# A change to a kernel

A Trainium2 kernel in raw Bass. Each change is traced through the code before it is run; then its result is given, and at the end why.

## The inputs

The reference program's inputs, by name, type and shape:

~~~text
L0_attn_x: float32 [4, 1024, 128]
L0_attn_norm_w: float32 [128]
L0_attn_Wq: float32 [128, 128]
L0_attn_Wk: float32 [128, 128]
L0_attn_Wv: float32 [128, 128]
L0_attn_Wo: float32 [128, 128]
L0_attn_Wu: float32 [128, 128]
L0_ffn_ln1_g: float32 [128]
L0_ffn_ln1_b: float32 [128]
L0_ffn_w_qkv: float32 [128, 384]
L0_ffn_b_qkv: float32 [384]
L0_ffn_w_o: float32 [128, 128]
L0_ffn_b_o: float32 [128]
L0_ffn_ln2_g: float32 [128]
L0_ffn_ln2_b: float32 [128]
L0_ffn_gate_w: float32 [128, 8]
L0_ffn_gate_b: float32 [8]
L0_ffn_W1: float32 [8, 128, 512]
L0_ffn_b1: float32 [8, 512]
L0_ffn_W2: float32 [8, 512, 128]
L0_ffn_b2: float32 [8, 128]
~~~

## The kernel

This version passes the check below. Parts that the changes do not touch are left out, as marked.

~~~python
import concourse.bass as bass
from concourse import mybir
from contextlib import ExitStack
FP32 = mybir.dt.float32
BF16 = mybir.dt.bfloat16
I32 = mybir.dt.int32
U32 = mybir.dt.uint32
ALU = mybir.AluOpType
ACT = mybir.ActivationFunctionType
X_AXIS = mybir.AxisListType.X
B, T, D = 4, 1024, 128
P = 128
TILES = T // P
H, DK = 16, 8
SEG = 32
NSEG = T // SEG
TSEG = P // SEG
EXPERTS, DFF = 8, 512
FC = DFF // P
HALF = T // 2
HT = TILES // 2
PVW = H * DK * DK
ZW = H * DK
EPS_LN, EPS_RMS = 1e-5, 1e-6
ATT_SCALE = float(DK) ** -0.5
GATE_SCALE = float(D) ** -0.5
MASKED = -1e30
SCORE_BANKS = 3
RING = 4
RSQRT_MAGIC = 0x5F3759DF
Q_PARTS = (0, 0, 0, 1, 1, 2)
K_PARTS = (0, 1, 2, 0, 1, 0)
QK_ROWS = DK * len(Q_PARTS)
SC_ROWS = QK_ROWS + 3
PAIRS = H // 2
BUFS = 4
HW = DK * DK + DK
STC = H * HW // 4
HSTEP = 2 * HALF // (H // 2)
UNITS = B * PAIRS
MAXIMA = 2 * TILES
(SCORES, WEIGH, SUMMED, SUMS, MAXIMUM, SPLIT, TURN, LOAD_PAIR, LOAD_ROWS, VALUES) = (
    "scores", "weigh", "summed", "sums", "maximum", "split", "turn", "load_pair", "load_rows", "values")
(SCALED, NORMED, PROJECTED, PRODUCTS, MEANS, SEGMENTS, WEIGHTS, GATES, PREFIX0, PREFIX1, STATES, RETRIEVE0, RETRIEVE1,
 NUMERATOR, RETRIEVED, AVERAGED, DIVIDED, OUTPUT) = (
    "scaled", "normed", "projected", "products", "means", "segments", "weights", "gates", "prefix0", "prefix1",
    "states", "retrieve0", "retrieve1", "numerator", "retrieved", "averaged", "divided", "output")
NORMS, TURN_X, QUERIES, KEYS, VALUE, CUT, WRITE_PARTS, LOAD_X = (
    "norms", "turn_x", "queries", "keys", "value", "cut", "write_parts", "load_x")
(SHIFT, TURN_ON, MIX, NORM2, TURN_Z, LOGITS, TOP, PICK, TURN_EW, BIAS2, HIDDEN, EXPERT, LOAD_EXPERT) = (
    "shift", "turn_on", "mix", "norm2", "turn_z", "logits", "top", "pick", "turn_ew", "bias2", "hidden", "expert",
    "load_expert")
LOAD_FINAL, SILU, DIVIDE, FINAL, STORE = "load_final", "silu", "divide", "final", "store"
SETUP, UNIT = "setup", "unit"
READER = {SETUP: "D", MAXIMUM: "D", TURN: "A", SUMS: "D", TURN_X: "D", QUERIES: "D", KEYS: "D", VALUE: "D",
          NORMED: "A", PROJECTED: "D", MEANS: "D", SEGMENTS: "D", GATES: "A", PREFIX0: "D", PREFIX1: "D", STATES: "D",
          RETRIEVE0: "D", RETRIEVE1: "D", DIVIDED: "A", OUTPUT: "D",
          TURN_ON: "A", MIX: "D", TURN_Z: "D", LOGITS: "D", TURN_EW: "A", BIAS2: "D", HIDDEN: "A", EXPERT: "D"}
DOUBLE = (MAXIMUM, PREFIX0, PREFIX1, RETRIEVE0, RETRIEVE1, TURN_ON, MIX, TURN_Z, TURN_EW, BIAS2, HIDDEN)
FREED = {SETUP: "bank_read", MAXIMUM: "max_read", TURN: "mrows_ready", SUMS: "on_ready", TURN_X: "hT_ready",
         QUERIES: "qkf_ready", KEYS: "qkf_ready", VALUE: "v_ready", NORMED: "xT_ready", PROJECTED: "qkmin_ready",
         MEANS: "um_ready", SEGMENTS: "sc_ready", GATES: "gT_ready", PREFIX0: "prefix_read", PREFIX1: "prod_ready",
         STATES: "state_ready", RETRIEVE0: "retrieve_read", RETRIEVE1: "prodr_ready", DIVIDED: "linT_ready",
         OUTPUT: "xout_ready", TURN_ON: "onT_ready", MIX: "x2_ready", TURN_Z: "h2T_ready", LOGITS: "logit_ready",
         TURN_EW: "ewT_ready", BIAS2: "acc_begun", HIDDEN: "hid_ready", EXPERT: "acc_step"}
SCORES_AT = tuple((s - 1.0, s - 0.5) for s in range(8))
WEIGH_AT = tuple(s + 0.3 for s in range(8))
MAXIMA_AT = tuple(0.1 + 0.35 * m for m in range(16))
PAIR_AT = ((LOAD_PAIR, 0.0), (VALUES, 1.0), (SPLIT, 5.65), (TURN, 6.3), (LOAD_ROWS, 6.31))
SUMMED_AT = 7.31
SUMS_AT = 8.6
LINEAR_AT = ((SCALED, -0.6), (NORMED, 0.4), (PROJECTED, 1.2), (PRODUCTS, 1.21), (MEANS, 2.2), (SEGMENTS, 3.2),
             (WEIGHTS, 3.7), (PREFIX0, 4.2), (GATES, 4.6), (PREFIX1, 5.0), (NUMERATOR, 5.01), (STATES, 5.4),
             (RETRIEVE0, 6.0), (RETRIEVE1, 6.7), (RETRIEVED, 6.71), (AVERAGED, 8.7), (DIVIDED, 9.7), (OUTPUT, 10.7))
ROUTE_AT = ((SHIFT, 0, 0.0), (TURN_ON, 0, 1.4), (MIX, 0, 2.4)) + tuple((NORM2, n, 2.9 + 0.5 * n) for n in range(8)) + (
    (TURN_Z, 0, 7.4), (LOGITS, 0, 8.4), (TOP, 0, 9.0), (TOP, 1, 9.5), (PICK, 0, 10.5), (TURN_EW, 0, 11.5),
    (BIAS2, 0, 12.5))
EXPERTS_AT = tuple(10.0 + 53.5 * n / 64 for n in range(64))
EXPERT_LOAD = 0.3
FINAL_AT = ((LOAD_FINAL, 0, 0.0), (SILU, 0, 3.5)) + tuple((DIVIDE, n, 4.5 + 0.7 * n) for n in range(8)) + (
    (FINAL, 0, 11.0), (STORE, 0, 13.0))
NORMS_AT = tuple(0.5 + 0.7 * n for n in range(11))
AHEAD_AT = ((TURN_X, 8.5), (QUERIES, 9.5), (CUT, 9.51), (KEYS, 10.2), (CUT, 10.21), (VALUE, 11.5), (WRITE_PARTS, 11.0),
            (WRITE_PARTS, 11.8))
AHEAD_HALVES = (16.0, 32.0)
def expert_tokens(b):
    e0 = b * EXPERTS
    for c in range(FC):
        yield (HIDDEN, e0, c)
    for e in range(EXPERTS):
        for q in range(FC):
            yield (EXPERT, e0 + e, q)
            if e + 1 < EXPERTS:
                yield (HIDDEN, e0 + e + 1, q)
def head():
    for j in range(4):
        yield (SETUP, 0, j)
    yield (UNIT, 0, 0)
    for hp in range(2):
        for n in range(len(NORMS_AT)):
            yield (NORMS, hp, n)
        yield (LOAD_X, hp + 1, 0)
        yield (TURN_X, hp, 0)
        yield (QUERIES, hp, 0)
        yield (CUT, 0, hp)
        yield (KEYS, hp, 0)
        yield (CUT, 1, hp)
        yield (VALUE, hp, 0)
        yield (WRITE_PARTS, 0, hp)
        yield (WRITE_PARTS, 1, hp)
        yield (UNIT, 0, 0)
    yield (VALUES, 0, 0)
    yield (LOAD_PAIR, 0, 0)
    yield (LOAD_PAIR, 1, 0)
    for m in range(MAXIMA):
        yield (MAXIMUM, 0, m)
    yield (SPLIT, 0, 0)
    yield (TURN, 0, 0)
    yield (LOAD_ROWS, 0, 0)
    yield (LOAD_EXPERT, 0, 0)
    yield (LOAD_EXPERT, 1, 0)
def placed():
    for u in range(UNITS + PAIRS):
        yield 8 * u, (UNIT, u, 0)
    for u in range(UNITS):
        at = 8 * u
        for s in range(TILES):
            for half in range(2):
                yield at + SCORES_AT[s][half], (SCORES, TILES * u + s, half)
            yield at + WEIGH_AT[s], (WEIGH, TILES * u + s, 0)
        yield at + SUMMED_AT, (SUMMED, u, 0)
        yield at + SUMS_AT, (SUMS, u, 0)
        if u + 1 < UNITS:
            for m in range(MAXIMA):
                yield at + MAXIMA_AT[m], (MAXIMUM, u + 1, m)
        for stage, step in PAIR_AT:
            pair = u + (2 if stage == LOAD_PAIR else 1)
            if pair < UNITS:
                yield at + step, (stage, pair, 0)
    for v in range(UNITS):
        for stage, step in LINEAR_AT:
            yield 8 * (v + PAIRS) + step, (stage, v, 0)
    for b in range(B):
        after, over = 64 * (b + 1), 64 * (b + 2)
        for stage, j, step in ROUTE_AT:
            yield after + step, (stage, b, j)
        for (stage, e, j), step in zip(expert_tokens(b), EXPERTS_AT):
            yield after + step, (stage, e, j)
            if stage == EXPERT and j == FC - 1 and e + 2 < B * EXPERTS:
                yield after + step + EXPERT_LOAD, (LOAD_EXPERT, e + 2, 0)
        for stage, j, step in FINAL_AT:
            yield over + step, (stage, b, j)
        if b:
            for half in range(2):
                hp = 2 * b + half
                at = 64 * (b - 1) + AHEAD_HALVES[half]
                for n, step in enumerate(NORMS_AT):
                    yield at + step, (NORMS, hp, n)
                if hp + 1 < 2 * B:
                    yield at + NORMS_AT[-1] + 0.01, (LOAD_X, hp + 1, 0)
                seen = {}
                for stage, step in AHEAD_AT:
                    w = seen.get(stage, 0)
                    seen[stage] = w + 1
                    yield at + step, ((stage, w, hp) if stage in (CUT, WRITE_PARTS) else (stage, hp, 0))
PLAN = tuple(head()) + tuple(token for _, token in sorted(placed(), key=lambda at: at[0]))
def allotted(plan):
    count, last, at, out = {}, {}, 0, []
    for stage, i, j in plan:
        if stage in READER:
# ... lines 171 to 175 left out
            for bank in range(first, first + width):
                if bank in last:
                    key, n = last[bank]
                    waits[key] = max(n, waits.get(key, 0))
            key = FREED[stage]
            count[key] = count.get(key, 0) + 1
            for bank in range(first, first + width):
                last[bank] = (key, count[key])
            out.append((first, tuple(sorted(waits.items()))))
            at = first + width
    return out
JOBS = allotted(PLAN)
class Ring:
    def __init__(self, banks, freed):
        self.banks, self.freed, self.n = banks, freed, 0
    def start(self, pe):
        first, waits = JOBS[self.n]
        for key, count in waits:
            pe.wait_ge(self.freed[key], count)
        self.n += 1
        return self.banks[:, first * HALF:]
class Taker:
    def __init__(self, banks, full):
        self.banks, self.full, self.n, self.k = banks, full, 0, 0
    def skip(self):
        self.n += 1
    def take(self, engine):
        self.k += 1
        engine.wait_ge(self.full, self.k)
        self.n += 1
        return self.banks[:, JOBS[self.n - 1][0] * HALF:]
def program(nc, x, norm_w, Wq, Wk, Wv, Wo, Wu, ln1_g, ln1_b, w_qkv, b_qkv, w_o, b_o,
            ln2_g, ln2_b, gate_w, gate_b, W1, b1, W2, b2, out):
    with ExitStack() as ctx:
        def sb(name, shape, dt=FP32):
            return ctx.enter_context(nc.sbuf_tensor(name, shape, dt))
        def sem(name):
            return ctx.enter_context(nc.semaphore(name))
# ... lines 214 to 244 left out
        mv_2 = sb("mv_2", [P, TILES, 2])
        var_2 = sb("var_2", [P, TILES])
        rs_2 = sb("rs_2", [P, TILES])
        var3 = sb("var3", [P, 3, HT])
        rs3 = sb("rs3", [P, 3, HT])
        r13 = sb("r13", [P, HT])
        rtmp = sb("rtmp", [P, 2 * HT])
        rtmp2 = sb("rtmp2", [P, 2 * HT])
        xh = sb("xh", [P, HT, D])
        hT = sb("hT", [P, HALF])
        qk_f = sb("qk_f", [P, 2, HALF])
        qk_r = sb("qk_r", [P, HALF])
        parts = sb("parts", [P, 2, 3, HALF], BF16)
        xs_all = sb("xs_all", [P, 3, TILES, D])
        rms_all = sb("rms_all", [P, B * TILES])
        v_all = sb("v_all", [P, 2, 2 * PAIRS, HT, 2 * DK])
        s_all = sb("s_all", [P, 2, TILES, D])
        acc = sb("acc", [P, 2, TILES, D])
        xsr = sb("xsr", [P, D])
        xT = sb("xT", [P, P])
        xnT = sb("xnT", [P, P])
        qk_min = sb("qk_min", [P, 2 * D])
        qk_pos = sb("qk_pos", [P, 2 * D])
        qk_exp = sb("qk_exp", [P, 2 * D])
        pqk = sb("pqk", [P, 2 * D])
        v_t = sb("v_t", [P, D])
        pv = sb("pv", [P, H, HW])
        u_both = sb("u_both", [P, 2, D])
        um = sb("um", [P, D])
        mT = sb("mT", [P, NSEG])
        msum = sb("msum", [P, TSEG])
        sc = sb("sc", [P, NSEG + 1])
        mx1 = sb("mx1", [P, 1])
        nb1 = sb("nb1", [P, 1])
        eg = sb("eg", [P, NSEG + 1])
        egsum = sb("egsum", [P, 1])
        egr = sb("egr", [P, 1])
        gates = sb("gates", [P, 4, NSEG])
        gate_cur = sb("gate_cur", [P, 1])
        gT = sb("gT", [P, P])
        state = sb("state", [P, 4, HW])
        prod = sb("prod", [P, PVW])
        prodz = sb("prodz", [P, ZW])
# ... lines 288 to 309 left out
        on = sb("on", [P, TILES, D])
# ... lines 311 to 328 left out
        psum = ctx.enter_context(nc.psum_tensor("psum", [P, 8, HALF], FP32))
# ... lines 330 to 332 left out
        scratch = nc.dram_tensor("qk_parts", (2, B * H, QK_ROWS, T), BF16, kind="Internal").ap()
        ld_w = sem("ld_w")
        pool_const = sem("pool_const")
        pool_step = sem("pool_step")
        dve_step = sem("dve_step")
        full_d = sem("full_d")
        full_a = sem("full_a")
        freed = {key: sem(key) for key in sorted(set(FREED.values()))}
        x_loaded = sem("x_loaded")
        x_used = sem("x_used")
        xh_ready = sem("xh_ready")
        parts_step = sem("parts_step")
        parts_ready = [sem(f"parts_ready{i}") for i in range(2)]
        parts_out = [sem(f"parts_out{i}") for i in range(2)]
        pair_loaded = [sem(f"pair_loaded{i}") for i in range(BUFS)]
        vbuf_ready = sem("vbuf_ready")
        mparts_ready = sem("mparts_ready")
        mrows_loaded = sem("mrows_loaded")
        score_full = sem("score_full")
        exp_done = sem("exp_done")
        e_used = sem("e_used")
        o_out = sem("o_out")
        xs_ready = sem("xs_ready")
        qkexp_ready = sem("qkexp_ready")
        pq_ready = sem("pq_ready")
        pv_ready = sem("pv_ready")
        mT_ready = sem("mT_ready")
        u_ready = sem("u_ready")
        nb_ready = sem("nb_ready")
        eg_ready = sem("eg_ready")
        gates_ready = sem("gates_ready")
        tree_step = sem("tree_step")
        num_ready = sem("num_ready")
        hret_ready = sem("hret_ready")
        lin_ready = sem("lin_ready")
        s_ready = sem("s_ready")
        z2_ready = sem("z2_ready")
        tdiff_ready = sem("tdiff_ready")
        texp_ready = sem("texp_ready")
        ew_ready = sem("ew_ready")
        xs_done = sem("xs_done")
        x2_begun = sem("x2_begun")
        w_loaded = [sem(f"w_loaded{i}") for i in range(2)]
        sg_exp = sem("sg_exp")
        sg_ready = sem("sg_ready")
# ... lines 378 to 386 left out
        N_LOADS = 20
        def row(v):
            return v.rearrange("(a n) -> a n", a=1)
        def need(engine, semaphore, value):
            if value > 0:
                engine.wait_ge(semaphore, value)
        def flat(t):
            return t.rearrange("p a n -> p (a n)")
        def by_head(t, h0=0, n=H):
            return t[:, h0 * DK:(h0 + n) * DK].rearrange("p (h k) -> p h k", k=DK)
        block = ctx.enter_context(nc.Block())
        @block.sync
        def _(sp):
            PARTS = (Q_PARTS, K_PARTS)
            WRITES = 16 * len(Q_PARTS)
            def write_parts(w, hp):
                sp.wait_ge(parts_ready[w], hp + 1)
                b, half = hp // 2, hp % 2
                for slot, part in enumerate(PARTS[w]):
                    sp.dma_start(scratch[w, b * H:(b + 1) * H, slot * DK:(slot + 1) * DK, half * HALF:(half + 1) * HALF],
                                 parts[:, w, part, :]).then_inc(parts_out[w], 16)
            def load_pair(pi):
                r = pi % BUFS
                for w in range(2):
                    sp.wait_ge(parts_out[w], 2 * WRITES * (pi // PAIRS + 1))
                need(sp, o_out, pi - 3)
                for w, buf in enumerate((qs[r], ks[r])):
                    for hd in range(2):
                        sp.dma_start(buf[64 * hd:64 * hd + QK_ROWS, :], scratch[w, pi * 2 + hd])\
                            .then_inc(pair_loaded[r], 16)
            def load_rows(pi):
                sp.wait_ge(freed["mrows_ready"], pi + 1)
                for hd in range(2):
                    sp.dma_start(qs[pi % BUFS][64 * hd + QK_ROWS:64 * hd + SC_ROWS, :],
                                 mrows[3 * TILES * hd:3 * TILES * (hd + 1), :]).then_inc(mrows_loaded, 16)
            def load_expert(ei):
                need(sp, freed["acc_step"], FC * (ei - 1))
                sp.dma_start(w1_buf[ei % 2][:, :], w1_dram[ei % EXPERTS]).then_inc(w_loaded[ei % 2], 16)
                sp.dma_start(w2_buf[ei % 2][:, :, :], w2_dram[ei % EXPERTS]).then_inc(w_loaded[ei % 2], 16)
# ... lines 426 to 439 left out
            for stage, i, j in PLAN:
                if stage == LOAD_X:
                    sp.wait_ge(x_used, i)
                    sp.dma_start(xin[:, :, :], x_halves[i]).then_inc(x_loaded, 16)
                elif stage == WRITE_PARTS:
                    write_parts(i, j)
                elif stage == LOAD_PAIR:
                    load_pair(i)
                elif stage == LOAD_ROWS:
                    load_rows(i)
                elif stage == LOAD_EXPERT:
                    load_expert(i)
                elif stage == LOAD_FINAL:
                    need(sp, stored, 16 * i)
                    sp.dma_start(fin[:, :, :], x_dram[i]).then_inc(fin_loaded, 16)
                elif stage == STORE:
                    sp.wait_ge(fin_done, i + 1)
                    sp.dma_start(out_dram[i], fin[:, :, :]).then_inc(stored, 16)
            sp.wait_ge(stored, 16 * B)
        @block.gpsimd
        def _(pool):
            step = 0
            def link(ins):
                nonlocal step
                step += 1
                ins.then_inc(pool_step, 1)
                pool.wait_ge(pool_step, step)
# ... lines 467 to 502 left out
            def values(pi):
                pool.wait_ge(freed["v_ready"], 2 * (pi // PAIRS) + 2)
                need(pool, o_out, pi - 1)
                for half in range(2):
                    ins = pool.tensor_copy(
                        vbuf[pi % 2][:, half * HT:(half + 1) * HT, :, 0:DK],
                        v_all[:, half, pi % (2 * PAIRS), :, :].rearrange("p t (h d) -> p t h d", d=DK))
                ins.then_inc(vbuf_ready, 1)
            def rounded(dst, src):
                return pool.tensor_tensor(dst, src, zero_col[:, :].broadcast_to([P, HALF]), ALU.add)
            def cut(w, hp):
                pool.wait_ge(freed["qkf_ready"], 2 * hp + w + 1)
                need(pool, parts_out[w], hp * 16 * len(Q_PARTS))
                at = 3 * (2 * hp + w)
                rounded(parts[:, w, 0, :], qk_f[:, w, :]).then_inc(parts_step, 1)
                pool.wait_ge(parts_step, at + 1)
                pool.tensor_tensor(qk_r[:, :], qk_f[:, w, :], parts[:, w, 0, :], ALU.subtract).then_inc(parts_step, 1)
                pool.wait_ge(parts_step, at + 2)
                rounded(parts[:, w, 1, :], qk_r[:, :]).then_inc(parts_step, 1)
                pool.wait_ge(parts_step, at + 3)
                pool.tensor_tensor(parts[:, w, 2, :], qk_r[:, :], parts[:, w, 1, :], ALU.subtract)\
                    .then_inc(parts_ready[w], 1)
            def products(v):
                pool.wait_ge(qkexp_ready, v + 1)
                pool.tensor_tensor(pqk[:, :], qk_exp[:, :], qk_pos[:, :], ALU.add).then_inc(pq_ready, 1)
                pool.wait_ge(pq_ready, v + 1)
                keys = pqk[:, D:2 * D].rearrange("p (h k) -> p h k", k=DK)
                vals = v_t[:, :].rearrange("p (h v) -> p h v", v=DK)
                pool.tensor_tensor(pv[:, :, 0:DK * DK].rearrange("p h (k v) -> p h k v", k=DK),
                                   keys.unsqueeze(3).broadcast_to([P, H, DK, DK]),
                                   vals.unsqueeze(2).broadcast_to([P, H, DK, DK]), ALU.mult)
                pool.tensor_copy(pv[:, :, DK * DK:HW], keys).then_inc(pv_ready, 1)
            def sum_keys(dst, src, at):
                s4 = src[:, :].rearrange("p (h k v) -> p h k v", k=DK, v=DK)
                pool.tensor_tensor(tree[:, :, :, :], s4[:, :, 0:4, :], s4[:, :, 4:8, :], ALU.add).then_inc(tree_step, 1)
                pool.wait_ge(tree_step, at + 1)
                pool.tensor_tensor(tree2[:, :, :, :], tree[:, :, 0:2, :], tree[:, :, 2:4, :], ALU.add)\
                    .then_inc(tree_step, 1)
                pool.wait_ge(tree_step, at + 2)
                return pool.tensor_tensor(dst[:, :].rearrange("p (h v) -> p h v", v=DK),
                                          tree2[:, :, 0, :], tree2[:, :, 1, :], ALU.add)
            def final(b):
                pool.wait_ge(sg_ready, TILES * (b + 1))
                pool.tensor_tensor(sg_e[:, :, :], acc[:, b % 2], sg_e[:, :, :], ALU.mult).then_inc(fin_step, 1)
                pool.wait_ge(fin_step, b * 2 + 1)
                pool.wait_ge(s_ready, TILES * (b + 1))
                pool.tensor_tensor(sg_e[:, :, :], sg_e[:, :, :], s_all[:, b % 2], ALU.mult).then_inc(fin_step, 1)
                pool.wait_ge(fin_step, b * 2 + 2)
                pool.wait_ge(fin_loaded, b * 16 + 16)
                pool.tensor_tensor(fin[:, :, :], fin[:, :, :], sg_e[:, :, :], ALU.add).then_inc(fin_done, 1)
            for stage, i, j in PLAN:
                if stage == VALUES:
                    values(i)
                elif stage == CUT:
                    cut(i, j)
                elif stage == PRODUCTS:
                    products(i)
                elif stage == NUMERATOR:
                    pool.wait_ge(freed["prod_ready"], i + 1)
                    sum_keys(num, prod, 4 * i).then_inc(num_ready, 1)
                elif stage == RETRIEVED:
                    pool.wait_ge(freed["prodr_ready"], i + 1)
                    sum_keys(hret, prodr, 4 * i + 2).then_inc(hret_ready, 1)
                elif stage == SHIFT:
                    need(pool, freed["acc_begun"], i)
                    need(pool, xs_done, 2 * i + 2)
                    pool.tensor_tensor(x2[:, :, :], xs_all[:, i % 3], bo_all[:, :].unsqueeze(1)
                                       .broadcast_to([P, TILES, D]), ALU.add).then_inc(x2_begun, 1)
                elif stage == FINAL:
                    final(i)
        @block.scalar
        def _(act):
            job = Taker(ring, full_a)
            act.wait_ge(pool_const, 2)
            def exps(g, half):
                need(act, e_used, g - 1)
                for hd in range(2):
                    n = 4 * g + 2 * half + hd
                    act.wait_ge(score_full, n + 1)
                    act.activation(ebuf[:, g % 2, 2 * half + hd, :], score[n % SCORE_BANKS][:, :], ACT.Exp,
                                   scale=ATT_SCALE).then_inc(exp_done, 1)
            for stage, i, j in PLAN:
                if READER.get(stage) == "D":
                    job.skip()
                if stage == SCORES:
                    exps(i, j)
                elif stage == SUMMED:
                    act.wait_ge(e_used, (i + 1) * TILES)
                    need(act, freed["on_ready"], i)
                    act.activation(ot[:, :], o_ps[:, :], ACT.Copy).then_inc(o_out, 1)
                elif stage == TURN:
                    bank = job.take(act)
                    need(act, mrows_loaded, 32 * i)
                    act.activation(mrows[:, :], bank[0:2 * 3 * TILES, 0:P], ACT.Copy).then_inc(freed["mrows_ready"], 1)
                elif stage == HIDDEN:
                    bank = job.take(act)
                    e = i % EXPERTS
                    act.activation(hid[i % 2][:, :, j, :], bank[:, 0:2 * HALF].rearrange("p (a n) -> p a n", a=2), ACT.Relu,
                                   bias=b1_cols[:, e * FC + j:e * FC + j + 1]).then_inc(freed["hid_ready"], 1)
                elif stage == NORMED:
                    bank = job.take(act)
                    act.activation(xT[:, :], bank[:, 0:P], ACT.Copy)
                    act.activation(xnT[:, :], bank[:, P:2 * P], ACT.Copy, scale=nw_col).then_inc(freed["xT_ready"], 1)
                elif stage == PROJECTED:
                    act.wait_ge(freed["qkmin_ready"], i + 1)
                    act.activation(qk_exp[:, :], qk_min[:, :], ACT.Exp).then_inc(qkexp_ready, 1)
                elif stage == SEGMENTS:
                    act.wait_ge(nb_ready, i + 1)
                    act.activation(eg[:, :], sc[:, :], ACT.Exp, bias=nb1[:, 0:1], scale=GATE_SCALE,
                                   accum_out=egsum[:, 0:1]).then_inc(eg_ready, 1)
                elif stage == GATES:
                    bank = job.take(act)
                    act.activation(gT[:, :], bank[:, 0:P], ACT.Copy).then_inc(freed["gT_ready"], 1)
                elif stage == DIVIDED:
                    bank = job.take(act)
                    act.activation(linT[:, :], bank[:, 0:P], ACT.Copy).then_inc(freed["linT_ready"], 1)
                elif stage == TURN_ON:
                    bank = job.take(act)
                    act.activation(onT[:, :], bank[:, 0:T], ACT.Copy).then_inc(freed["onT_ready"], 1)
                elif stage == TOP and j == 0:
                    act.wait_ge(tdiff_ready, i + 1)
                    act.activation(texp[:, :], tdiff[:, :], ACT.Exp).then_inc(texp_ready, 1)
                elif stage == TURN_EW:
                    bank = job.take(act)
                    act.activation(ewT[:, :], bank[0:EXPERTS, 0:T], ACT.Copy).then_inc(freed["ewT_ready"], 1)
                elif stage == SILU:
                    act.wait_ge(freed["acc_step"], FC * EXPERTS * (i + 1))
                    need(act, fin_done, i)
                    act.activation(sg_e[:, :, :], acc[:, i % 2], ACT.Exp, scale=-1.0).then_inc(sg_exp, 1)
        @block.vector
        def _(dve):
            chain = [0]
            job = Taker(ring, full_d)
            def link(ins):
                chain[0] += 1
                ins.then_inc(dve_step, 1)
                dve.wait_ge(dve_step, chain[0])
            def done():
                link(nc.vector.memset(rtmp2[:, 0:1], 0.0))
            def end_chain():
                done()
                dve.sem_clear(dve_step)
                chain[0] = 0
            def rsqrt_start(dst, src):
                a = rtmp[:, 0:dst.shape[-1]]
                link(nc.vector.tensor_scalar(a.bitcast(I32), src.bitcast(I32), 1, None, ALU.arith_shift_right))
                link(nc.vector.tensor_scalar(dst.bitcast(I32), a.bitcast(I32), -1, RSQRT_MAGIC, ALU.mult, ALU.add))
            def rsqrt_step(dst, src):
                c = rtmp2[:, 0:dst.shape[-1]]
                link(nc.vector.tensor_tensor(c, dst, dst, ALU.mult))
                link(nc.vector.tensor_tensor(c, c, src, ALU.mult))
                link(nc.vector.tensor_scalar(c, c, -0.5, 1.5, ALU.mult, ALU.add))
                link(nc.vector.tensor_tensor(dst, dst, c, ALU.mult))
            outer, both = rs3[:, 0, :], rs3[:, 1:3, :].rearrange("p a t -> p (a t)")
            outer_var, both_var = var3[:, 0, :], var3[:, 1:3, :].rearrange("p a t -> p (a t)")
            def norms(hp, n):
# ... lines 659 to 664 left out
                elif n == 1:
                    for t in range(HT):
                        ins = nc.vector.bn_aggr(mv[:, t, :], bn6[:, t, :])
                    link(ins)
                    link(nc.vector.tensor_scalar(outer_var, mv[:, :, 1], EPS_LN, None, ALU.add))
                    rsqrt_start(outer, outer_var)
                elif n in (2, 3, 4):
                    rsqrt_step(outer, outer_var)
                elif n == 5:
                    link(nc.vector.tensor_tensor(outer_var, mv[:, :, 1], outer, ALU.mult))
                    link(nc.vector.tensor_tensor(outer_var, outer_var, outer, ALU.mult))
                    nc.vector.tensor_scalar(var3[:, 1, :], outer_var, EPS_RMS, None, ALU.add)
                    link(nc.vector.tensor_scalar(var3[:, 2, :], outer_var, EPS_LN, None, ALU.add))
                    rsqrt_start(both, both_var)
                elif n == 6:
# ... lines 680 to 696 left out
            def times_queries(dst, bank, h0):
                return nc.vector.tensor_tensor(
                    dst[:, h0 * 64:(h0 + 8) * 64].rearrange("p (h k v) -> p h k v", k=DK, v=DK),
                    bank[:, 0:2 * HALF].rearrange("p (h x) -> p h x", x=HSTEP)[:, :, 0:DK * DK]
                    .rearrange("p h (k v) -> p h k v", k=DK),
                    by_head(pqk, h0, 8).unsqueeze(3).broadcast_to([P, 8, DK, DK]), ALU.mult)
            def divisors(bank, n):
                return nc.vector.tensor_tensor(
                    by_head(prodz, 8 * n, 8), bank[:, 0:2 * HALF].rearrange("p (h x) -> p h x", x=HSTEP)[:, :, DK * DK:HW],
                    by_head(pqk, 8 * n, 8), ALU.mult)
            def split_maxima():
                done()
                link(nc.vector.tensor_tensor(mtop[:, :, :], mx[:, 0], mx[:, 1], ALU.max))
                link(nc.vector.tensor_copy(mrow16[:, :, 0, :], mtop[:, :, :]))
                link(nc.vector.tensor_tensor(mres[:, :, :], mtop[:, :, :], mrow16[:, :, 0, :], ALU.subtract))
                link(nc.vector.tensor_copy(mrow16[:, :, 1, :], mres[:, :, :]))
                link(nc.vector.tensor_tensor(mrow16[:, :, 2, :], mres[:, :, :], mrow16[:, :, 1, :], ALU.subtract))
                nc.vector.tensor_copy(mparts[:, 0:2 * 3 * TILES], mrow16[:, :, :, :].rearrange("p h s t -> p (h s t)"))\
                    .then_inc(mparts_ready, 1)
            def take_sums(ui, bank):
                o4 = bank[:, 0:HALF].rearrange("p (i j r) -> p i j r", i=HT, r=32)
                link(nc.vector.reciprocal(osum[:, :, :], o4[:, :, :, DK]))
                at = (ui % PAIRS) * 2 * DK
                for i in range(HT):
                    ins = nc.vector.tensor_tensor(
                        on[:, i:TILES:HT, at:at + 2 * DK].rearrange("p q (h d) -> p h q d", d=DK),
                        o4[:, i, :, 0:DK].rearrange("p (h q) d -> p h q d", q=2),
                        osum[:, i, :].rearrange("p (h q) -> p h q", q=2).unsqueeze(3).broadcast_to([P, 2, 2, DK]),
                        ALU.mult)
                ins.then_inc(freed["on_ready"], 1)
            def rows8(bank):
                return bank[:, 0:T].rearrange("p (t d) -> p t d", d=D)
            dve.wait_ge(ld_w, 16 * N_LOADS)
            dve.wait_ge(pool_const, 2)
            for stage, i, j in PLAN:
# ... lines 732 to 735 left out
                elif stage == SETUP:
                    bank = job.take(dve)
                    if j == 0:
                        ins = nc.vector.tensor_copy(flat(wT[:, 0:3, :]), bank[:, 0:3 * P])
# ... lines 740 to 748 left out
                elif stage == NORMS:
                    norms(i, j)
                elif stage == TURN_X:
                    bank = job.take(dve)
                    nc.vector.tensor_scalar(hT[:, :], bank[:, 0:HALF], g1_col, c1_col, ALU.mult, ALU.add)\
                        .then_inc(freed["hT_ready"], 1)
                elif stage in (QUERIES, KEYS):
                    w = 0 if stage == QUERIES else 1
                    bank = job.take(dve)
                    need(dve, parts_ready[w], i)
                    nc.vector.tensor_scalar(qk_f[:, w, :], bank[:, 0:HALF], (bq_col, bk_col)[w], None, ALU.add)\
                        .then_inc(freed["qkf_ready"], 1)
                elif stage == VALUE:
                    bank = job.take(dve)
                    b, half = i // 2, i % 2
                    for t in range(HT):
                        ins = nc.vector.tensor_tensor(
                            v_all[:, half, (b % 2) * PAIRS:(b % 2 + 1) * PAIRS, t, :],
                            bank[:, t * P:(t + 1) * P].rearrange("p (a c) -> p a c", c=2 * DK),
                            bv_all[:, :].rearrange("p (a c) -> p a c", c=2 * DK), ALU.add)
                    ins.then_inc(freed["v_ready"], 1)
                elif stage == MAXIMUM:
                    bank = job.take(dve)
                    nc.vector.tensor_reduce(mx[:, j % 2, :, j // 2], bank[:, 0:2 * HALF].rearrange("p (a n) -> p a n", a=2), X_AXIS,
                                            ALU.max).then_inc(freed["max_read"], 1)
                elif stage == SPLIT:
                    split_maxima()
                elif stage == SUMS:
                    take_sums(i, job.take(dve))
                elif stage == SCALED:
                    nc.vector.tensor_scalar(xsr[:, :], xs_all[:, i // TILES % 3, i % TILES, :], rms_all[:, i:i + 1], None,
                                            ALU.mult).then_inc(xs_ready, 1)
                elif stage == PROJECTED:
                    bank = job.take(dve)
                    nc.vector.tensor_scalar(qk_pos[:, :], bank[:, 0:2 * D], 0.0, None, ALU.max)
                    nc.vector.tensor_copy(v_t[:, :], bank[:, 2 * D:3 * D])
                    nc.vector.tensor_scalar(qk_min[:, :], bank[:, 0:2 * D], 0.0, None, ALU.min)\
                        .then_inc(freed["qkmin_ready"], 1)
                    link(nc.vector.tensor_reduce(msum[:, :], xT[:, :].rearrange("p (n c) -> p n c", c=SEG), X_AXIS,
                                                 ALU.add))
                    t = i % TILES
                    nc.vector.tensor_scalar(mT[:, t * TSEG:(t + 1) * TSEG], msum[:, :], 1.0 / SEG, None, ALU.mult)\
                        .then_inc(mT_ready, 1)
                elif stage == MEANS:
                    bank = job.take(dve)
                    nc.vector.tensor_copy(flat(u_both[:, :, :]), bank[:, 0:2 * D]).then_inc(u_ready, 1)
                    dve.wait_ge(u_ready, i + 1)
                    nc.vector.tensor_tensor(um[:, :], bank[:, 2 * D:3 * D], u_both[:, 1, :], ALU.mult)\
                        .then_inc(freed["um_ready"], 1)
                    dve.wait_ge(freed["um_ready"], i + 1)
                    nc.vector.tensor_reduce(sc[:, NSEG:NSEG + 1], um[:, :], X_AXIS, ALU.add)
                elif stage == SEGMENTS:
                    bank = job.take(dve)
                    nc.vector.tensor_tensor(sc[:, 0:NSEG], bank[:, 0:NSEG], seg_mask[:, i % TILES, :], ALU.add)\
                        .then_inc(freed["sc_ready"], 1)
                    dve.wait_ge(freed["sc_ready"], i + 1)
                    link(nc.vector.tensor_reduce(mx1[:, :], sc[:, :], X_AXIS, ALU.max))
                    nc.vector.tensor_scalar(nb1[:, :], mx1[:, :], -GATE_SCALE, None, ALU.mult).then_inc(nb_ready, 1)
                elif stage == WEIGHTS:
                    dve.wait_ge(eg_ready, i + 1)
                    link(nc.vector.reciprocal(egr[:, :], egsum[:, :]))
                    nc.vector.tensor_scalar(gate_cur[:, :], eg[:, NSEG:NSEG + 1], egr[:, 0:1], None, ALU.mult)
                    nc.vector.tensor_scalar(gates[:, :, :], eg[:, 0:NSEG].unsqueeze(1).broadcast_to([P, 4, NSEG]),
                                            egr[:, 0:1], None, ALU.mult).then_inc(gates_ready, 1)
                elif stage == PREFIX0:
                    bank = job.take(dve)
                    need(dve, num_ready, i)
                    times_queries(prod, bank, 0)
                    divisors(bank, 0).then_inc(freed["prefix_read"], 1)
                elif stage == PREFIX1:
                    bank = job.take(dve)
                    divisors(bank, 1)
                    times_queries(prod, bank, 8).then_inc(freed["prod_ready"], 1)
                elif stage == STATES:
                    bank = job.take(dve)
                    whole = flat(state[:, :, :])
                    if i % TILES == 0:
# ... lines 826 to 828 left out
                    ins.then_inc(freed["state_ready"], 1)
                elif stage == RETRIEVE0:
                    bank = job.take(dve)
                    need(dve, hret_ready, i)
                    times_queries(prodr, bank, 0).then_inc(freed["retrieve_read"], 1)
                elif stage == RETRIEVE1:
                    bank = job.take(dve)
                    times_queries(prodr, bank, 8).then_inc(freed["prodr_ready"], 1)
                elif stage == AVERAGED:
                    dve.wait_ge(num_ready, i + 1)
                    link(nc.vector.tensor_reduce(den[:, :], by_head(prodz), X_AXIS, ALU.add))
                    link(nc.vector.tensor_scalar(den[:, :], den[:, :], EPS_RMS, None, ALU.add))
                    link(nc.vector.reciprocal(rden[:, :], den[:, :]))
                    nc.vector.tensor_tensor(lin[:, :].rearrange("p (h v) -> p h v", v=DK), by_head(num),
                                            rden[:, :].unsqueeze(2).broadcast_to([P, H, DK]), ALU.mult)\
                        .then_inc(lin_ready, 1)
                elif stage == OUTPUT:
                    b, t = i // TILES, i % TILES
                    bank = job.take(dve)
                    nc.vector.tensor_tensor(xout[:, :], bank[:, 0:D], xs_all[:, b % 3, t, :], ALU.add)\
                        .then_inc(freed["xout_ready"], 1)
                    dve.wait_ge(freed["xout_ready"], i + 1)
                    dve.wait_ge(gates_ready, i + 1)
                    dve.wait_ge(hret_ready, i + 1)
                    need(dve, fin_done, b - 1)
                    nc.vector.scalar_tensor_tensor(s_all[:, b % 2, t, :], xout[:, :], gate_cur[:, 0:1], hret[:, :],
                                                   ALU.mult, ALU.add).then_inc(s_ready, 1)
                elif stage == MIX:
                    bank = job.take(dve)
                    dve.wait_ge(x2_begun, i + 1)
                    nc.vector.tensor_tensor(x2[:, :, :], rows8(bank), x2[:, :, :], ALU.add)\
                        .then_inc(freed["x2_ready"], 1)
                elif stage == NORM2:
                    if j < 2:
                        dve.wait_ge(freed["x2_ready"], i + 1)
# ... lines 864 to 866 left out
                    elif j == 2:
                        for t in range(TILES):
                            ins = nc.vector.bn_aggr(mv_2[:, t, :], bn6_2[:, t, :])
                        link(ins)
                        link(nc.vector.tensor_scalar(var_2[:, :], mv_2[:, :, 1], EPS_LN, None, ALU.add))
                        rsqrt_start(rs_2[:, :], var_2[:, :])
                    elif j < 6:
# ... lines 874 to 944 left out
        def _(pe):
            def mm(dst, lhsT, rhs, first=True, last=True, **kw):
                return pe.matmul(dst, lhsT, rhs, start=first, stop=last, **kw)
            job = Ring(ring, freed)
            def full(ins, stage):
                ins.then_inc(full_d if READER[stage] == "D" else full_a, 1)
            def columns(bank, j):
                return bank[:, (j % 2) * HALF:(j % 2 + 1) * HALF].rearrange("p (h x) -> p h x", x=HSTEP)
            def scores(g, half):
                if g % TILES == 0 and half == 0:
                    pe.wait_ge(mrows_loaded, 32 * (g // TILES + 1))
                r, s = g // TILES % BUFS, g % TILES
                for hd in range(2):
                    n = 4 * g + 2 * half + hd
                    need(pe, exp_done, n - SCORE_BANKS + 1)
                    rows = slice(64 * hd, 64 * hd + SC_ROWS)
                    mm(score[n % SCORE_BANKS][:, :], ks[r][rows, s * P:(s + 1) * P],
                       qs[r][rows, half * HALF:(half + 1) * HALF]).then_inc(score_full, 1)
            def weigh(g):
                ui, s = g // TILES, g % TILES
                pe.wait_ge(exp_done, 4 * g + 4)
                if s == 0:
                    need(pe, o_out, ui)
                    pe.wait_ge(vbuf_ready, ui + 1)
                for hd in range(2):
                    for half in range(2):
                        j = 2 * hd + half
                        ins = mm(o_ps[32 * j:32 * j + 32, :], vbuf[ui % 2][:, s, hd, :],
                                 ebuf[:, s % 2, 2 * half + hd, :], s == 0, s == TILES - 1)
                ins.then_inc(e_used, 1)
            def prefix(bank, v, n):
                for j in (2 * n, 2 * n + 1):
                    at = columns(bank, j)[:, :, 0:HW]
                    ins = mm(at, tri[:, :], pv[:, 4 * j:4 * j + 4, :], True, v % TILES == 0)
                    if v % TILES:
                        ins = mm(at, last_seg[:, j, :], state[:, :, :], False, True)
                return ins
            def retrieve(bank, n):
                for j in (2 * n, 2 * n + 1):
                    strip = slice(32 * j, 32 * j + 32)
                    ins = mm(columns(bank, j)[:, :, 0:DK * DK], gT[strip, :], state[strip, :, 0:DK * DK])
                return ins
            def by_tile(bank, op):
                for t in range(TILES):
                    ins = op(bank[:, t * P:(t + 1) * P], t, slice(t * P, (t + 1) * P))
                return ins
            pe.wait_ge(ld_w, 16 * N_LOADS)
            pe.wait_ge(pool_const, 2)
            for stage, i, j in PLAN:
# ... lines 994 to 1067 left out
                elif stage == PROJECTED:
                    pe.wait_ge(freed["xT_ready"], i + 1)
                    full(mm(bank[:, 0:3 * D], xnT[:, :], flat(wT[:, 0:3, :])), stage)
                elif stage == MEANS:
# ... lines 1072 to 1081 left out
                elif stage == PREFIX0:
                    pe.wait_ge(pv_ready, i + 1)
                    full(prefix(bank, i, 0), stage)
                elif stage == PREFIX1:
# ... lines 1086 to 1123 left out
_INS = ['L0_attn_x', 'L0_attn_norm_w', 'L0_attn_Wq', 'L0_attn_Wk', 'L0_attn_Wv', 'L0_attn_Wo', 'L0_attn_Wu',
# ... lines 1125 to 1127 left out
_OUTS = [((B, T, D), 'float32')]
def kernel(**inputs):
# ... lines 1130 to 1135 left out
    for name in _INS:
        a = _np.ascontiguousarray(inputs[name])
        arrays[f"in_{name}_dram"] = a
        args.append(nc.dram_tensor(f"in_{name}_dram", a.shape, _mybir.dt.from_np(a.dtype), kind="ExternalInput").ap())
    for i, (shape, dtype) in enumerate(_OUTS):
        dt = _mybir.dt.from_np(_np.dtype(dtype))
        args.append(nc.dram_tensor(f"out_{i}_dram", shape, dt, kind="ExternalOutput").ap())
# ... lines 1143 to 1146 left out
~~~

## The check

Each version is built for the chip and then run in the instruction-level simulator with its race detector on. The run must end, and the outputs must be finite and agree with the reference within bounds. A version can fail by a data race, a semaphore race, a deadlock, NaN or inf, wrong values, a read of memory that it has not written, or a refusal by the build. The simulator fills memory that was never written with NaN and refuses most reads of bytes that still belong to an earlier tile.

## Change 1, to the kernel above

~~~diff
--- before.py
+++ after.py
@@ -53,35 +53,44 @@
 LOAD_FINAL, SILU, DIVIDE, FINAL, STORE = "load_final", "silu", "divide", "final", "store"
 SETUP, UNIT = "setup", "unit"
 READER = {SETUP: "D", MAXIMUM: "D", TURN: "A", SUMS: "D", TURN_X: "D", QUERIES: "D", KEYS: "D", VALUE: "D",
-          NORMED: "A", PROJECTED: "D", MEANS: "D", SEGMENTS: "D", GATES: "A", PREFIX0: "D", PREFIX1: "D", STATES: "D",
+          NORMED: "A", PROJECTED: "A", MEANS: "D", SEGMENTS: "D", GATES: "A", PREFIX0: "D", PREFIX1: "D", STATES: "D",
           RETRIEVE0: "D", RETRIEVE1: "D", DIVIDED: "A", OUTPUT: "D",
           TURN_ON: "A", MIX: "D", TURN_Z: "D", LOGITS: "D", TURN_EW: "A", BIAS2: "D", HIDDEN: "A", EXPERT: "D"}
 DOUBLE = (MAXIMUM, PREFIX0, PREFIX1, RETRIEVE0, RETRIEVE1, TURN_ON, MIX, TURN_Z, TURN_EW, BIAS2, HIDDEN)
 FREED = {SETUP: "bank_read", MAXIMUM: "max_read", TURN: "mrows_ready", SUMS: "on_ready", TURN_X: "hT_ready",
-         QUERIES: "qkf_ready", KEYS: "qkf_ready", VALUE: "v_ready", NORMED: "xT_ready", PROJECTED: "qkmin_ready",
+         QUERIES: "qkf_ready", KEYS: "qkf_ready", VALUE: "v_ready", NORMED: "xT_ready", PROJECTED: "qkexp_ready",
          MEANS: "um_ready", SEGMENTS: "sc_ready", GATES: "gT_ready", PREFIX0: "prefix_read", PREFIX1: "prod_ready",
          STATES: "state_ready", RETRIEVE0: "retrieve_read", RETRIEVE1: "prodr_ready", DIVIDED: "linT_ready",
          OUTPUT: "xout_ready", TURN_ON: "onT_ready", MIX: "x2_ready", TURN_Z: "h2T_ready", LOGITS: "logit_ready",
          TURN_EW: "ewT_ready", BIAS2: "acc_begun", HIDDEN: "hid_ready", EXPERT: "acc_step"}
-SCORES_AT = tuple((s - 1.0, s - 0.5) for s in range(8))
-WEIGH_AT = tuple(s + 0.3 for s in range(8))
-MAXIMA_AT = tuple(0.1 + 0.35 * m for m in range(16))
-PAIR_AT = ((LOAD_PAIR, 0.0), (VALUES, 1.0), (SPLIT, 5.65), (TURN, 6.3), (LOAD_ROWS, 6.31))
-SUMMED_AT = 7.31
-SUMS_AT = 8.6
-LINEAR_AT = ((SCALED, -0.6), (NORMED, 0.4), (PROJECTED, 1.2), (PRODUCTS, 1.21), (MEANS, 2.2), (SEGMENTS, 3.2),
-             (WEIGHTS, 3.7), (PREFIX0, 4.2), (GATES, 4.6), (PREFIX1, 5.0), (NUMERATOR, 5.01), (STATES, 5.4),
-             (RETRIEVE0, 6.0), (RETRIEVE1, 6.7), (RETRIEVED, 6.71), (AVERAGED, 8.7), (DIVIDED, 9.7), (OUTPUT, 10.7))
-ROUTE_AT = ((SHIFT, 0, 0.0), (TURN_ON, 0, 1.4), (MIX, 0, 2.4)) + tuple((NORM2, n, 2.9 + 0.5 * n) for n in range(8)) + (
-    (TURN_Z, 0, 7.4), (LOGITS, 0, 8.4), (TOP, 0, 9.0), (TOP, 1, 9.5), (PICK, 0, 10.5), (TURN_EW, 0, 11.5),
-    (BIAS2, 0, 12.5))
-EXPERTS_AT = tuple(10.0 + 53.5 * n / 64 for n in range(64))
+SCORES_AT = ((-0.893, -0.466), (0.071, 0.650), (0.848, 1.933), (2.295, 2.620), (3.061, 4.208), (4.504, 4.609),
+    (4.951, 5.300), (5.701, 6.559))
+WEIGH_AT = (0.459, 1.838, 2.456, 3.294, 4.683, 5.676, 6.904, 7.259)
+MAXIMA_AT = (-0.649, 0.307, 0.720, 1.924, 1.938, 2.251, 2.576, 2.757, 2.994, 3.157, 4.276, 4.451, 4.521, 4.605,
+    5.234, 5.826)
+PAIR_AT = ((LOAD_PAIR, 2.936), (VALUES, 1.368), (SPLIT, 4.528), (TURN, 5.493), (LOAD_ROWS, 5.495))
+SUMMED_AT = 7.206
+SUMS_AT = 8.817
+LINEAR_AT = ((SCALED, -2.122), (NORMED, -0.444), (PROJECTED, 1.041), (PRODUCTS, 2.699), (MEANS, 1.524), (SEGMENTS,
+    1.939), (WEIGHTS, 4.616), (PREFIX0, 4.034), (GATES, 5.490), (PREFIX1, 5.016), (NUMERATOR, 7.025), (STATES,
+    5.591), (RETRIEVE0, 6.931), (RETRIEVE1, 7.075), (RETRIEVED, 8.144), (AVERAGED, 7.661), (DIVIDED, 9.783),
+    (OUTPUT, 11.478))
+ROUTE_AT = ((SHIFT, 0, -0.770), (TURN_ON, 0, 1.517), (MIX, 0, 3.530), (NORM2, 0, 3.666), (NORM2, 1, 3.753), (NORM2,
+    2, 3.874), (NORM2, 3, 4.621), (NORM2, 4, 5.248), (NORM2, 5, 5.554), (NORM2, 6, 5.975), (NORM2, 7, 6.580),
+    (TURN_Z, 0, 8.840), (LOGITS, 0, 9.908), (TOP, 0, 11.020), (TOP, 1, 11.421), (PICK, 0, 11.547), (TURN_EW, 0,
+    12.688), (BIAS2, 0, 13.175))
+EXPERTS_AT = (10.018, 10.121, 11.518, 11.619, 13.841, 14.084, 15.407, 15.938, 16.271, 17.508, 17.531, 18.367,
+    19.506, 19.910, 21.032, 21.533, 21.860, 22.701, 22.885, 23.695, 25.456, 27.563, 27.851, 27.978, 30.072, 31.514,
+    31.627, 32.268, 33.545, 33.685, 35.137, 35.807, 35.927, 35.990, 36.192, 38.295, 39.790, 40.909, 41.625, 42.087,
+    42.653, 43.553, 43.645, 44.635, 45.440, 45.622, 47.815, 48.169, 49.519, 49.951, 50.007, 51.578, 53.862, 54.334,
+    55.672, 56.143, 56.148, 57.006, 57.205, 58.164, 60.580, 61.336, 62.375, 65.409)
 EXPERT_LOAD = 0.3
-FINAL_AT = ((LOAD_FINAL, 0, 0.0), (SILU, 0, 3.5)) + tuple((DIVIDE, n, 4.5 + 0.7 * n) for n in range(8)) + (
-    (FINAL, 0, 11.0), (STORE, 0, 13.0))
-NORMS_AT = tuple(0.5 + 0.7 * n for n in range(11))
-AHEAD_AT = ((TURN_X, 8.5), (QUERIES, 9.5), (CUT, 9.51), (KEYS, 10.2), (CUT, 10.21), (VALUE, 11.5), (WRITE_PARTS, 11.0),
-            (WRITE_PARTS, 11.8))
+FINAL_AT = ((LOAD_FINAL, 0, -0.817), (SILU, 0, 3.728), (DIVIDE, 0, 6.195), (DIVIDE, 1, 7.450), (DIVIDE, 2, 8.698),
+    (DIVIDE, 3, 9.249), (DIVIDE, 4, 9.860), (DIVIDE, 5, 10.632), (DIVIDE, 6, 12.135), (DIVIDE, 7, 12.623), (FINAL,
+    0, 14.111), (STORE, 0, 14.330))
+NORMS_AT = (-2.076, -0.328, 0.484, 1.164, 2.575, 3.053, 4.052, 4.942, 5.401, 6.116, 6.322)
+AHEAD_AT = ((TURN_X, 7.626), (QUERIES, 9.370), (CUT, 9.536), (KEYS, 11.557), (CUT, 11.246), (VALUE, 13.938),
+    (WRITE_PARTS, 11.928), (WRITE_PARTS, 10.381))
 AHEAD_HALVES = (16.0, 32.0)
 def expert_tokens(b):
     e0 = b * EXPERTS
@@ -263,7 +272,6 @@
         xsr = sb("xsr", [P, D])
         xT = sb("xT", [P, P])
         xnT = sb("xnT", [P, P])
-        qk_min = sb("qk_min", [P, 2 * D])
         qk_pos = sb("qk_pos", [P, 2 * D])
         qk_exp = sb("qk_exp", [P, 2 * D])
         pqk = sb("pqk", [P, 2 * D])
@@ -353,7 +361,6 @@
         e_used = sem("e_used")
         o_out = sem("o_out")
         xs_ready = sem("xs_ready")
-        qkexp_ready = sem("qkexp_ready")
         pq_ready = sem("pq_ready")
         pv_ready = sem("pv_ready")
         mT_ready = sem("mT_ready")
@@ -523,8 +530,10 @@
                 pool.tensor_tensor(parts[:, w, 2, :], qk_r[:, :], parts[:, w, 1, :], ALU.subtract)\
                     .then_inc(parts_ready[w], 1)
             def products(v):
-                pool.wait_ge(qkexp_ready, v + 1)
-                pool.tensor_tensor(pqk[:, :], qk_exp[:, :], qk_pos[:, :], ALU.add).then_inc(pq_ready, 1)
+                pool.wait_ge(freed["qkexp_ready"], v + 1)
+                need(pool, freed["prodr_ready"], v)
+                pool.scalar_tensor_tensor(pqk[:, :], qk_exp[:, :], 1.0, qk_pos[:, :], ALU.min, ALU.add)\
+                    .then_inc(pq_ready, 1)
                 pool.wait_ge(pq_ready, v + 1)
                 keys = pqk[:, D:2 * D].rearrange("p (h k) -> p h k", k=DK)
                 vals = v_t[:, :].rearrange("p (h v) -> p h v", v=DK)
@@ -604,8 +613,11 @@
                     act.activation(xT[:, :], bank[:, 0:P], ACT.Copy)
                     act.activation(xnT[:, :], bank[:, P:2 * P], ACT.Copy, scale=nw_col).then_inc(freed["xT_ready"], 1)
                 elif stage == PROJECTED:
-                    act.wait_ge(freed["qkmin_ready"], i + 1)
-                    act.activation(qk_exp[:, :], qk_min[:, :], ACT.Exp).then_inc(qkexp_ready, 1)
+                    bank = job.take(act)
+                    need(act, pv_ready, i)
+                    act.activation(qk_exp[:, :], bank[:, 0:2 * D], ACT.Exp)
+                    act.activation(qk_pos[:, :], bank[:, 0:2 * D], ACT.Relu)
+                    act.activation(v_t[:, :], bank[:, 2 * D:3 * D], ACT.Copy).then_inc(freed["qkexp_ready"], 1)
                 elif stage == SEGMENTS:
                     act.wait_ge(nb_ready, i + 1)
                     act.activation(eg[:, :], sc[:, :], ACT.Exp, bias=nb1[:, 0:1], scale=GATE_SCALE,
@@ -779,11 +791,7 @@
                     nc.vector.tensor_scalar(xsr[:, :], xs_all[:, i // TILES % 3, i % TILES, :], rms_all[:, i:i + 1], None,
                                             ALU.mult).then_inc(xs_ready, 1)
                 elif stage == PROJECTED:
-                    bank = job.take(dve)
-                    nc.vector.tensor_scalar(qk_pos[:, :], bank[:, 0:2 * D], 0.0, None, ALU.max)
-                    nc.vector.tensor_copy(v_t[:, :], bank[:, 2 * D:3 * D])
-                    nc.vector.tensor_scalar(qk_min[:, :], bank[:, 0:2 * D], 0.0, None, ALU.min)\
-                        .then_inc(freed["qkmin_ready"], 1)
+                    dve.wait_ge(freed["xT_ready"], i + 1)
                     link(nc.vector.tensor_reduce(msum[:, :], xT[:, :].rearrange("p (n c) -> p n c", c=SEG), X_AXIS,
                                                  ALU.add))
                     t = i % TILES
~~~

### Trace

1. The diff, in order.
- READER[PROJECTED] goes "D" to "A". FREED[PROJECTED] goes "qkmin_ready" to "qkexp_ready".
- Every `*_AT` table gets new numbers, so PLAN order and the bank numbers in JOBS change.
- `qk_min` and the standalone `qkexp_ready` semaphore go.
- `products` waits `freed["qkexp_ready"]` and `prodr_ready` >= v, and uses Pool `scalar_tensor_tensor` (min 1.0, add).
- ScalarE PROJECTED takes the bank, waits `pv_ready` >= i, and writes `qk_exp`, `qk_pos`, `v_t`.
- VectorE PROJECTED loses its take and three ops, and gains a wait on `xT_ready`.

2. Names and counts. `freed` is built from `set(FREED.values())`, so `qkexp_ready` exists and `qkmin_ready` does not. The printed lines use the old name nowhere. The hidden parts of `allotted` and the PE body do not show the rest. ScalarE skips READER "D" jobs and takes PROJECTED; PE's `full` picks `full_a`. VectorE's skip is in hidden lines. One `qkexp_ready` increment per token, on the last of three bank reads, matches one count per token in `allotted`. ScalarE is strict FIFO.

3. Arithmetic. Old: exp(min(q,0)) + max(q,0). New: min(exp(q),1) + relu(q). For q=-2: 0.135+0. For q=3: min(20.1,1)+3=4. Equal. Exp of a positive q reaches inf only above about 88. The operand order (out, in0, scalar, in1, op0, op1) matches the VectorE call at OUTPUT. All Pool operands are SBUF, so no PSUM access arises.

4. Can ScalarE overwrite `qk_exp`, `qk_pos`, `v_t` while Pool reads tile v-1? v=0 needs nothing. v=1 needs `pv_ready` >= 1, which rides the final Pool copy of `products(0)`, after the `pqk` op was awaited by `pq_ready` and after the multiply that reads `v_t`. The same holds at v=31 with 31.

5. Can `products(v)` overwrite `pqk` or `pv` early? The removed route ran through VectorE PROJECTED. The replacement is `prodr_ready` >= v, set by RETRIEVE1 of v-1. On VectorE that follows PREFIX0 (4.034), PREFIX1 (5.016), STATES (5.591) and RETRIEVE0 (6.931), each taking a bank after PE's matmuls. So the reads of `pqk` and PE's printed reads of `pv` are finished.

6. VectorE PROJECTED reads `xT` after `xT_ready` >= i+1, and NORMED (-0.444) precedes 1.041. Is `xT` of tile v-1 overwritten early? SCALED v at -2.122 is 5.878 into the previous tile, after VectorE's read at 1.041. Its `xs_ready` presumably leads PE into NORMED; that PE line is left out. `mT` is rewritten after VectorE took MEANS and SEGMENTS of v-1.

7. Linear order. WEIGHTS 4.616 now follows PREFIX0, which uses no gates in the printed `prefix`. GATES 5.490 follows WEIGHTS. OUTPUT v lands at 3.478 of the next tile, before WEIGHTS rewrites `gate_cur` at 4.616. AVERAGED 7.661 follows NUMERATOR 7.025; the next `num` write waits for `prod_ready` of the next tile, behind AVERAGED on VectorE. RETRIEVED 8.144 precedes OUTPUT 11.478. `tree_step` goes 4i then 4i+2 in order.

8. Attention order. `exps(g)` needs WEIGH g-2: S2 0.848 after W0 0.459; S5 4.504 after W3 3.294; S6 4.951 after W4 4.683; S7 5.701 after W5 5.676; next S0 7.107 after W6 6.904; next S1 8.071 after W7 7.259. WEIGH g needs both halves: W4 4.683 after 4.208, W7 7.259 after 6.559. All hold.

9. SUMMED is at 7.206 but WEIGH 7 is at 7.259. ScalarE stops on `e_used` >= 8(i+1). Can PE reach WEIGH 7? Its exponentials were issued before 7.206, and no periodic, expert, route or look-ahead token falls between. PE gets there and ScalarE resumes.

10. Look-ahead order: WRITE_PARTS w=1 at 10.381, CUT w=1 at 11.246, KEYS at 11.557. SP waits on Pool, Pool on VectorE. The windows in a 64-step batch are 26.381 to 27.557 and 42.381 to 43.557. Held back on SP is LOAD_PAIR at 26.936 or 42.936, whose pair is first used about 4.4 steps later, at the next -0.649. LOAD_EXPERT falls at 23.185, 31.927, 36.492, 43.945, outside. Pool's PRODUCTS (2.699) is ahead of its block at 3.246, and NUMERATOR (7.025) is needed later. VectorE's OUTPUT at 3.478 waits for nothing of Pool later than RETRIEVED at 0.144. No cycle closes.

11. SPLIT is at 4.528, but MAXIMA_AT[13..15] are 4.605, 5.234, 5.826. For pair u+1, `split_maxima` reads `mx` before jobs 13, 14, 15 write `mx[:,1,:,6]`, `mx[:,0,:,7]`, `mx[:,1,:,7]`. Unwritten memory? The head writes all 16 for pair 0 before its SPLIT, so the slots hold the previous pair's maxima. A race? Both are on VectorE; the read is linked before later writes, and the next split starts with `done()`.

12. Does a stale maximum change values? It becomes the three extra rows of `qs`, a per-query offset on the scores. `take_sums` multiplies by the reciprocal of the summed column `DK`, so a common factor exp(offset) cancels. Harm needs a maximum differing by about 88 after ATT_SCALE 0.354. Normalised inputs make moderate scores likely; the weights' scale is not printed. Jobs 14 and 15 follow LOAD_ROWS at 5.495; their matmul lines are hidden, but reading only QK_ROWS rows is disjoint from rows 48 to 50.

13. Routing and experts. MIX 3.530, NORM2 3.666 to 6.580, TURN_Z 8.840, first HIDDEN 10.018, TURN_EW 12.688, BIAS2 13.175, first EXPERT 13.841. Weight loads precede use: 17.831 before index 13 at 19.910; 43.945 before 45.622. The last EXPERT at 65.409 precedes SILU at 67.728. SUMS of the last pair at 0.817 precedes TURN_ON at 1.517; the next `on` write at 8.817 follows MIX.

14. The next half's NORMS 0 (29.924) comes just before VALUE (29.938). VALUE writes `v_all`; `hT` is next written at 39.6. The hidden NORMS 0 body cannot be checked.

15. Weighing. No certain fault follows. The riskiest change is SPLIT reading three old maxima, closed numerically by the reciprocal of the sum in `take_sums`; very large scores would turn it into inf or wrong values. The riskiest new access is ScalarE's `v_t` write, closed by `need(act, pv_ready, i)`. A pass is the forecast, with step 12 as the main reservation.

Verdict before the run: it passes the check (chance of passing: 71 in 100).

### Result

The version was refused by the build.

~~~text
ValueError: I-831: Engine Pool is invalid for TensorScalarPtr instruction. Must be DVE. A scalar_tensor_tensor runs only on the Vector engine (DVE), and the compiler refuses the program. Use nc.vector.scalar_tensor_tensor
  line 1151, in kernel: program(nc, *args)
  line 466, in program: @block.gpsimd
  line 568, in _: products(i)
  line 535, in products: pool.scalar_tensor_tensor(pqk[:, :], qk_exp[:, :], 1.0, qk_pos[:, :], ALU.min, ALU.add)\
~~~

## Trying a fix

The build refuses `pool.scalar_tensor_tensor(pqk[:, :], ...)` in `products`, message line 535: the compiler accepts that instruction, reported as TensorScalarPtr, only on the Vector engine. The change put it there because `qk_exp` now holds exp(q) unclamped, and Pool was given min(exp(q), 1) and the add at once. Step 3 compared operand order and memory, not the engine. The repair tried here clamps elsewhere and leaves Pool an add. VectorE would take back work that the change removed. ScalarE already owns the bank: Relu with scale -1.0 gives max(-q, 0), and Exp with scale -1.0 gives exp(min(q, 0)). The second reads what the first wrote, so it needs a semaphore wait. No other printed Pool line uses `scalar_tensor_tensor`; the one at OUTPUT is on VectorE.

~~~diff
--- before.py
+++ after.py
@@ -362,4 +362,5 @@
         o_out = sem("o_out")
         xs_ready = sem("xs_ready")
+        qkneg_ready = sem("qkneg_ready")
         pq_ready = sem("pq_ready")
         pv_ready = sem("pv_ready")
@@ -533,6 +534,5 @@
                 pool.wait_ge(freed["qkexp_ready"], v + 1)
                 need(pool, freed["prodr_ready"], v)
-                pool.scalar_tensor_tensor(pqk[:, :], qk_exp[:, :], 1.0, qk_pos[:, :], ALU.min, ALU.add)\
-                    .then_inc(pq_ready, 1)
+                pool.tensor_tensor(pqk[:, :], qk_exp[:, :], qk_pos[:, :], ALU.add).then_inc(pq_ready, 1)
                 pool.wait_ge(pq_ready, v + 1)
                 keys = pqk[:, D:2 * D].rearrange("p (h k) -> p h k", k=DK)
@@ -616,5 +616,7 @@
                     bank = job.take(act)
                     need(act, pv_ready, i)
-                    act.activation(qk_exp[:, :], bank[:, 0:2 * D], ACT.Exp)
+                    act.activation(qk_exp[:, :], bank[:, 0:2 * D], ACT.Relu, scale=-1.0).then_inc(qkneg_ready, 1)
+                    act.wait_ge(qkneg_ready, i + 1)
+                    act.activation(qk_exp[:, :], qk_exp[:, :], ACT.Exp, scale=-1.0)
                     act.activation(qk_pos[:, :], bank[:, 0:2 * D], ACT.Relu)
                     act.activation(v_t[:, :], bank[:, 2 * D:3 * D], ACT.Copy).then_inc(freed["qkexp_ready"], 1)
~~~

Pool keeps only the `tensor_tensor` add that the passing kernel used, and the two activations use forms already present. `qkneg_ready` rises once per tile just before its wait, so it cannot block; it restores the semaphore count of the passing kernel. `pv_ready` still guards the overwrite. The remaining risk is what the refusal hid: the new order in every table, the early SPLIT with three old maxima, and left-out PE and VectorE lines. A pass is more likely than not. Chance of passing: 77 in 100.

The patched version passed the check.

The run confirms that the refused Pool call was the only fault the check finds; the patched version was not run on a chip. The patch cures the fault for the check. It adds work on ScalarE: a fourth activation and a self-wait on `qkneg_ready`. The fused call could instead stand on VectorE, taking work back. "The two activations use forms already present" is true of Exp with `scale=-1.0`; no earlier printed Relu has a scale.

## Why change 1 failed

The rule comes from the build's message: a `scalar_tensor_tensor` runs only on the Vector engine. A constant scalar such as 1.0 and operands all in SBUF do not change that.

Before the change, the same call stood, in the printed lines, only under `nc.vector` at OUTPUT, and `products` used `tensor_tensor` and `tensor_copy`. Shapes, values, waits and token order played no part in the refusal.

On a chip. The build refuses this version, so no program exists and nothing reaches a chip.

The trace in hindsight. Step 3 went wrong. It reached the exact call, noted that "The operand order (out, in0, scalar, in1, op0, op1) matches the VectorE call at OUTPUT", and closed with "All Pool operands are SBUF, so no PSUM access arises". Whether Pool may execute the instruction was assumed.

The printed code gave a warning: every printed Pool compute call before the change is a `tensor_tensor` or a `tensor_copy`. An instruction kind new to an engine needed its own question. Matching another engine's call settles only the signature.

Step 15 named the `v_t` write as the riskiest new access and spent its reservation on very large scores. The build stopped before either was reached. The patched version keeps the new tables and the early SPLIT of steps 11 and 12 and passes, so the three old maxima do no harm within the check's bounds on its inputs; larger scores are untested. Step 12 also misplaced a token: job 14 is at 5.234, before LOAD_ROWS at 5.495, so only job 15 at 5.826 follows it. Step 9 said that no route token falls between SUMMED at 7.206 and WEIGH 7 at 7.259. SHIFT at -0.770 falls at 7.230 of the last pair of each batch. In the printed lines SHIFT is work for Pool alone, and its waits do not hold PE or ScalarE, so the conclusion of step 9 stands. The algebra of step 3 and the `pv_ready` and `prodr_ready` reasoning of steps 4 and 5 hold on the printed lines.

To carry over. When a change fuses two operations or introduces an instruction kind on Pool, check that this engine may run that instruction before tracing its values and semaphores. A `scalar_tensor_tensor` belongs on the Vector engine, even with a constant scalar and all operands in SBUF.
